# A change to a kernel

A Trainium2 kernel in raw Bass. Each change is traced through the code before it is run; then its result is given, and at the end why.

## The inputs

The reference program's inputs, by name, type and shape:

~~~text
L0_attn_x: float32 [2, 1024, 512]
L0_attn_Wq: float32 [512, 512]
L0_attn_bq: float32 [512]
L0_attn_Wk: float32 [512, 512]
L0_attn_bk: float32 [512]
L0_attn_Wv: float32 [512, 512]
L0_attn_bv: float32 [512]
L0_attn_Wo: float32 [512, 512]
L0_attn_bo: float32 [512]
L0_ffn_gate_w: float32 [1792, 512]
L0_ffn_gate_su: float32 [1792, 4]
L0_ffn_gate_sv: float32 [4, 512]
L0_ffn_up_w: float32 [1792, 512]
L0_ffn_up_su: float32 [1792, 4]
L0_ffn_up_sv: float32 [4, 512]
L0_ffn_down_w: float32 [512, 1792]
L0_ffn_down_su: float32 [512, 4]
L0_ffn_down_sv: float32 [4, 1792]
L1_attn_in_proj_w: float32 [10304, 512]
L1_attn_conv_weight: float32 [6144, 4]
L1_attn_conv_bias: float32 [6144]
L1_attn_dt_bias: float32 [64]
L1_attn_A_log: float32 [64]
L1_attn_D: float32 [64]
L1_attn_norm_weight: float32 [4096]
L1_attn_out_proj_w: float32 [512, 4096]
L1_ffn_w_gate_up: float32 [2752, 512]
L1_ffn_w_down: float32 [512, 1376]
~~~

## The kernel

This version passes the check below. Parts that the changes do not touch are left out, as marked.

~~~python
from contextlib import ExitStack
import concourse.bass as bass
from concourse import mybir
ALU = mybir.AluOpType
ACT = mybir.ActivationFunctionType
AX = mybir.AxisListType
F32 = mybir.dt.float32
F32R = mybir.dt.float32r
BF16 = mybir.dt.bfloat16
B, L, D = 2, 1024, 512
P = 128
TT = L // P
KT = D // P
HALF = 512
EPS = 1e-5
NEG = -1e30
AH, HD = 32, 16
QUAD = 4
NQ = AH // QUAD
VW = HD + 1
ROWS = 3 * HD
NF0 = 1792 // P
NF1 = (1376 + P - 1) // P
RANK = 4
MH, MP, MN, MG, MK = 64, 64, 128, 8, 4
HPG = MH // MG
GI = HPG * MP
XT = GI // P
CT = XT + 2
UNITS = 2 * MG
CPH = HALF // P
PROJ_AT = [(0, 1), (2,), (3, 4), (5,)]
SPLIT_AT = {1: (0, 1), 2: (2,), 3: (3, 4), 4: (5,)}
W_PER_G = CT + KT + XT
PROJ_PER_B = 2 * CT * MG
START = 1
ATT, PROJ, FFN0, STEPS_DT, MAMBA, FFN1, PHASES = range(7)
POST, PRE = range(2)
def build(nc, x, w_attn, qk_bias, bv, bo, w_ffn0, lr0, lr0_const, w_ffn1,
          w_mamba, w_dt, conv_par, dt_bias, a_log, d_skip, out):
    ctx = ExitStack()
    with ctx:
        def sb(name, shape, dt=F32, stack=ctx):
            return stack.enter_context(nc.sbuf_tensor(name, shape, dt))
        def sem(name):
            return ctx.enter_context(nc.semaphore(name))
        banks = ctx.enter_context(nc.psum_tensor("banks", [P, 8, HALF], F32))
        bank = [banks[:, i, :] for i in range(8)]
        X = sb("X", [P, TT, D])
        Y = sb("Y", [P, TT, D])
# ... lines 51 to 55 left out
        after = sb("after", [P, P])
        after_r = sb("after_r", [P, P], F32R)
        quarter = sb("quarter", [P, P])
        half_neg = sb("half_neg", [P, TT])
        stats = sb("stats", [P, 2, TT, 6])
# ... lines 61 to 67 left out
        with ExitStack() as s:
            V = sb("V", [P, TT, AH, VW], stack=s)
# ... lines 70 to 110 left out
        with ExitStack() as s:
            EC, WE, ED, DTH, AHI, ALO = range(6)
            tab = sb("tab", [P, 6, TT, MH], stack=s)
            d_half = sb("d_half", [P, MH], stack=s)
            with ExitStack() as s2:
# ... lines 116 to 118 left out
                wg_hi = sb("wg_hi", [P, KT, D], F32R, stack=s2)
                wg_lo = sb("wg_lo", [P, KT, D], F32R, stack=s2)
                wy_hi = sb("wy_hi", [P, XT, D], F32R, stack=s2)
                wy_lo = sb("wy_lo", [P, XT, D], F32R, stack=s2)
                cpar = sb("cpar", [P, CT * (MK + 1) + XT], stack=s2)
                gt = sb("gt", [P, 6, TT, HPG], stack=s2)
                gd = sb("gd", [P, 2, HPG], stack=s2)
                xbc = [sb(f"xbc{i}", [P, CT, HALF], stack=s2) for i in range(2)]
                carry = sb("carry", [P, CT, MK - 1], stack=s2)
                conv = [sb(f"conv{i}", [P, HALF], stack=s2) for i in range(2)]
                with ExitStack() as s3:
                    wdt_raw = sb("wdt_raw", [P, KT, MH], stack=s3)
                    wdt_hi = sb("wdt_hi", [P, KT, MH], F32R, stack=s3)
                    wdt_lo = sb("wdt_lo", [P, KT, MH], F32R, stack=s3)
                    dtb = sb("dtb", [P, MH], stack=s3)
                    alog = sb("alog", [P, MH], stack=s3)
                    neg_a = sb("neg_a", [P, MH], stack=s3)
                    dsk = sb("dsk", [P, MH], stack=s3)
                    dt_turned = sb("dt_turned", [MH, L], stack=s3)
                    dt_in = sb("dt_in", [P, TT, MH], stack=s3)
                    dt_abs = sb("dt_abs", [P, TT, MH], stack=s3)
                    dt_sp = sb("dt_sp", [P, TT, MH], stack=s3)
                    a_all = sb("a_all", [P, TT, MH], stack=s3)
                    a_r = sb("a_r", [P, TT, MH], F32R, stack=s3)
                x_tm = sb("x_tm", [P, GI], stack=s2)
                b_tm = sb("b_tm", [P, MN], stack=s2)
                cb = sb("cb", [P, P], stack=s2)
                au_hi = sb("au_hi", [P, HPG, P], F32R, stack=s2)
                au_lo = sb("au_lo", [P, HPG, P], F32R, stack=s2)
                decay = sb("decay", [P, HPG, P], stack=s2)
                xdt = sb("xdt", [P, GI], stack=s2)
                xw = sb("xw", [P, GI], stack=s2)
                xd = sb("xd", [P, GI], stack=s2)
                state = sb("state", [P, GI], stack=s2)
                g_th = sb("g_th", [P, GI], stack=s2)
                yv = sb("yv", [P, GI], stack=s2)
                ss = sb("ss", [P, 1], stack=s2)
                rg = sb("rg", [P, 1], stack=s2)
                yn = sb("yn", [P, GI], stack=s2)
                yt_hi = sb("yt_hi", [P, XT, P], F32R, stack=s2)
                yt_lo = sb("yt_lo", [P, XT, P], F32R, stack=s2)
        consts_ready = sem("consts_ready")
        phase_end = sem("phase_end")
        held_waits = sem("held_waits")
        x_in = [sem("x_in0"), sem("x_in1")]
        out_done = [sem("out_done0"), sem("out_done1")]
        var_ready, rstd_ready = [sem("post_var"), sem("pre_var")], [sem("post_rstd"), sem("pre_rstd")]
        y_normed, x_added = sem("y_normed"), sem("x_added")
        xn_ready, xt_done, xt_hi, xt_free = (sem(n) for n in ("xn_ready", "xt_done", "xt_hi", "xt_free"))
        wv_in, wv_ready, v_used = sem("wv_in"), sem("wv_ready"), sem("v_used")
        wo_in, wo_ready, at_done, at_hi, at_free, o_done, o_free = (
            sem(n) for n in ("wo_in", "wo_ready", "at_done", "at_hi", "at_free", "o_done", "o_free"))
        wqk_in, wqk_ready, wqk_used = sem("wqk_in"), sem("wqk_ready"), sem("wqk_used")
# ... lines 172 to 178 left out
        exp_done = [sem("exp_done0"), sem("exp_done1")]
        masked = [sem("masked0"), sem("masked1")]
        pv_done, ot_ready, o_zero = sem("pv_done"), sem("ot_ready"), sem("o_zero")
        F = [{n: sem(f"{n}_{i}") for n in (
# ... lines 183 to 195 left out
        xtr_done, x_tm_ready = sem("xtr_done"), sem("x_tm_ready")
        bc_done, bc_ready = sem("bc_done"), sem("bc_ready")
        au_ready, d_done, decay_ready, m_ready = (sem(n) for n in ("au_ready", "d_done", "decay_ready", "m_ready"))
        pool_x = sem("pool_x")
# ... lines 200 to 202 left out
        yt_done, yt_hi_ready, yt_ready, mo_done, mo_used = (
            sem(n) for n in ("yt_done", "yt_hi_ready", "yt_ready", "mo_done", "mo_used"))
        st_mm, state_ready, state_dec = sem("st_mm"), sem("state_ready"), sem("state_dec")
        started = [*out_done, phase_end, *exp_done, ot_ready, mt_in, gate_used, gate_done, yn_ready, yt_ready, x_tm_ready,
                   bc_ready, d_done, decay_ready, pool_x, inter_done, inter_used, intra_done, y_ready, ss_ready,
                   mo_done, mo_used, st_mm]
        block = ctx.enter_context(nc.Block())
        def held(eng, semaphore, value):
            eng.wait_ge(semaphore, value)
            eng.sem_inc(held_waits, 1)
        def leave(eng, b, phase):
            eng.drain().then_inc(phase_end, 1)
        def enter(eng, b, phase):
            held(eng, phase_end, START + b * (5 * PHASES) + 5 * phase)
        STEPS = [(s, j) for s in range(2) for j in range(CPH * (s + 1))]
        PIECES = [(h, i, s, min((i + 1) * P - s * HALF, HALF), s == i // CPH)
                  for h in range(QUAD) for i in range(TT) for s in range(i // CPH + 1)]
        NS, NP = len(STEPS), len(PIECES)
        RING = 4 * (NQ // 2) + TT + NQ * (NP + 3)
        RING_BANKS = (4, 5, 7)
        STACKED = 16 * 6 * QUAD
        AHEAD = 6
# ... lines 225 to 259 left out
        ORDER = list(attention_order())
        def m_uses(last):
            uses = []
            for c in range(TT):
                s = c // CPH
                if not (last and s == 1):
                    uses += [("proj", s * CT + ft) for ft in PROJ_AT[c % CPH]]
                uses.append(("gate", c))
            return uses
# ... lines 269 to 278 left out
                def load_qk(f):
                    if f > 0:
                        held(sp, wqk_ready, b * 8 + 2 * f)
                        held(sp, part_lo_ready, b * 16 + 4 * f)
                    sp.dma_start(wqk_raw[:], w_attn[KT + 2 * f:KT + 2 * f + 2].rearrange("n p c -> p n c")
                                 ).then_inc(wqk_in, 16)
                    sp.dma_start(qk_b[:], qk_bias[f]).then_inc(wqk_in, 16)
# ... lines 286 to 299 left out
                def put_maxima(t):
                    held(sp, mt_ready, b * NQ + t + 1)
                    for r, part in ((0, mt_hi), (1, mt_lo)):
                        at = 64 * (t % 2) + ROWS + r
                        sp.dma_start(stack_q[t // 2 % 2][at:at + 1, :, :].bitcast(F32),
                                     part[:].bitcast(F32)).then_inc(mt_in, 16)
                def ones_in(buf):
                    for row in (ROWS, ROWS + 1, 64 + ROWS, 64 + ROWS + 1):
                        sp.dma_start(stack_k[buf][row:row + 1, :, :].bitcast(F32), ones[0:QUAD * TT, :]
                                     ).then_inc(ones_rows, 16)
# ... lines 310 to 342 left out
                    def load(p, par, first):
                        t = p * 2 + par
                        if not first:
                            held(sp, f["w_ready"], (b * n + t) * 3 - 3)
                        sp.dma_start(f_raw[par][:], w[t].rearrange("m p c -> p m c")).then_inc(f[f"raw_in{par}"], 16)
                        if lowrank:
                            sp.dma_start(f_lr[par][:], lr0[t]).then_inc(f[f"raw_in{par}"], 16)
# ... lines 350 to 363 left out
                def m_load(g, at, use, first=False):
                    if not first:
                        held(sp, m_split, b * (MG * W_PER_G) + use - 1)
                    sp.dma_start(m_raw[:, at % 2, :], w_mamba[g, at]).then_inc(m_raw_in[at % 2], 16)
# ... lines 368 to 370 left out
                def m_group(g, last):
                    for n in range(CT, W_PER_G):
                        m_load(g, n, g * W_PER_G + n)
                    if not last:
                        for n in range(CT - 1):
                            m_load(g + 1, n, g * W_PER_G + (W_PER_G + n))
                        held(sp, conv_ready, b * PROJ_PER_B + g * (2 * CT) + 2 * CT)
                        held(sp, m_split, b * (MG * W_PER_G) + g * W_PER_G + W_PER_G)
                        sp.dma_start(cpar[:], conv_par[g + 1]).then_inc(cpar_in, 16)
                        m_load(g + 1, CT - 1, g * W_PER_G + (W_PER_G + CT - 1))
# ... lines 381 to 395 left out
        def _(pe):
            pe.wait_ge(consts_ready, 1)
            def three(dst, a_hi, a_lo, w_hi, w_lo, kt, first, last):
                pe.matmul(dst, a_hi(kt), w_hi(kt), start=first, stop=False)
                pe.matmul(dst, a_lo(kt), w_hi(kt), start=False, stop=False)
                return pe.matmul(dst, a_hi(kt), w_lo(kt), start=False, stop=last)
            def tokens(dst, i, w_hi, w_lo, cols=None):
                tok = slice(i * P, (i + 1) * P)
                for kt in range(KT):
                    r = three(dst, lambda k: xhi[:, k, tok], lambda k: xlo[:, k, tok],
                              lambda k: w_hi[:, k, :], lambda k: w_lo[:, k, :], kt, kt == 0, kt == KT - 1)
                return r
            def features(dst, w_hi, w_lo, s):
                tok = slice(s * HALF, (s + 1) * HALF)
                for kt in range(KT):
                    r = three(dst, lambda k: w_hi[:, k * P:(k + 1) * P], lambda k: w_lo[:, k * P:(k + 1) * P],
                              lambda k: xhi[:, k, tok], lambda k: xlo[:, k, tok], kt, kt == 0, kt == KT - 1)
                return r
            def norm_turn(e):
                for i in range(TT):
                    pe.wait_ge(xn_ready, e * TT + i + 1)
                    if i >= 2:
                        pe.wait_ge(xt_free, e * TT + i - 1)
                    for k in range(KT):
                        r = pe.transpose(bank[i % 2][:, k * P:(k + 1) * P], xn[:, i % 2, k * P:(k + 1) * P],
                                         ident[:])
                    r.then_inc(xt_done, 1)
                pe.wait_ge(xt_free, e * TT + TT)
# ... lines 424 to 442 left out
                def gate(t, par, s, first=False):
                    if s == 0:
                        pe.wait_ge(f["w_ready"], (b * n + t) * 3 + 1)
                    if not first:
                        pe.wait_ge(f["hf_done"], (b * n + t) * 2 + s - 1)
                    features(bank[2 * s][:], f_hi[par][:, 0, :], f_lo[par][:, 0, :], s).then_inc(f["g_done"], 1)
                def up(t, par, s):
                    if s == 0:
                        pe.wait_ge(f["w_ready"], (b * n + t) * 3 + 2)
                    features(bank[2 * s + 1][:], f_hi[par][:, 1, :], f_lo[par][:, 1, :], s).then_inc(f["u_done"], 1)
                def down(t, par, i, first=False):
                    if i == 0:
                        pe.wait_ge(f["w_ready"], (b * n + t) * 3 + 3)
                    if i % CPH == 0:
                        pe.wait_ge(f["h_ready"], (b * n + t) * 2 + (i // CPH + 1))
                    for i in (i, i + 1):
                        if not (first and i < 2):
                            pe.wait_ge(f["dn_used"], (b * n + t) * TT + i - 1)
                        tok = slice(i * P, (i + 1) * P)
                        three(bank[6 + i % 2][:], lambda k: h_hi[par][:, tok], lambda k: h_lo[par][:, tok],
                              lambda k: f_hi[par][:, 2, :], lambda k: f_lo[par][:, 2, :], 0, True, True
                              ).then_inc(f["dn_done"], 1)
                def step(p, par, more2, more1, first=False):
                    t = p * 2 + par
                    for q in range(4):
                        if more2 and lowrank and q < 3:
                            factor(p + 1, par, q)
                        if more1:
                            (gate if q % 2 == 0 else up)(t + 1, 1 - par, q // 2)
                        down(t, par, 2 * q, first)
# ... lines 473 to 487 left out
            with pe.Fori(0, B) as b:
# ... lines 489 to 492 left out
                for what, *arg in ORDER:
# ... lines 494 to 548 left out
                    elif what == "values":
# ... lines 550 to 555 left out
                        for p in range(2):
                            if j * P >= s * HALF:
                                pe.wait_ge(masked[p], b * (NQ * TT) + (t * TT + j + 1))
                            else:
                                pe.wait_ge(exp_done[p], START + it + 1)
# ... lines 561 to 610 left out
                def decay_sums():
                    pe.wait_ge(dt_a, b + 1)
                    for k, m in enumerate((upto, after, ones)):
                        pe.matmul(bank[5 + k][:], m[:], a_all[:].rearrange("p c h -> p (c h)"), start=True, stop=True
                                  ).then_inc(dt_cs, 1)
                def project(g, s, ft):
                    pe.wait_ge(m_split, b * (MG * W_PER_G) + g * W_PER_G + (ft + 1))
                    features(bank[ft % 2][:], wx_hi[:, ft, :], wx_lo[:, ft, :], s).then_inc(proj_done, 1)
                def bank_read(g, at, uses):
                    if at < 2:
                        pe.wait_ge(conv_ready, b * PROJ_PER_B + CT + g * (2 * CT))
                        pe.wait_ge(gate_used, START + (b * MG + g) * TT)
                        return
                    kind, n = uses[at - 2]
                    if kind == "proj":
                        pe.wait_ge(conv_ready, b * PROJ_PER_B + CT + g * (2 * CT) + (n + 1))
                    else:
                        pe.wait_ge(gate_used, START + (b * MG + g) * TT + (n + 1))
                def turn_out(it):
                    pe.wait_ge(yn_ready, START + it + 1)
                    for k in range(XT):
                        r = pe.transpose(bank[2][:, k * P:(k + 1) * P], yn[:, k * P:(k + 1) * P], ident[:])
                    r.then_inc(yt_done, 1)
                def project_out(it):
                    pe.wait_ge(yt_ready, START + it + 1)
                    for k in range(XT):
                        r = three(bank[3][:], lambda q: yt_hi[:, q, :], lambda q: yt_lo[:, q, :],
                                  lambda q: wy_hi[:, q, :], lambda q: wy_lo[:, q, :], k, k == 0, k == XT - 1)
                    r.then_inc(mo_done, 1)
                def decays(it):
                    pe.wait_ge(au_ready, it + 1)
                    pe.wait_ge(decay_ready, START + it)
                    for q in range(2):
                        h4 = slice(q * HPG // 2, (q + 1) * HPG // 2)
                        dst = bank[4 + q][:].rearrange("p (h l) -> p h l", l=P)
                        pe.matmul(dst, after_r[:], au_hi[:, h4, :], start=True, stop=False)
                        r = pe.matmul(dst, after_r[:], au_lo[:, h4, :], start=False, stop=True)
                    r.then_inc(d_done, 1)
                def m_group(g, first, last):
                    uses = m_uses(last)
                    at = 0
                    for c in range(TT):
# ... lines 653 to 662 left out
                        pe.wait_ge(mo_used, START + (it if start else it - 1))
                        pe.wait_ge(bc_ready, START + it)
                        pe.transpose(bank[3][:, 0:P], xbc[s][:, XT, ck], ident[:])
                        pe.matmul(bank[3][:, P:2 * P], xbc[s][:, XT, ck], xbc[s][:, XT + 1, ck],
                                  start=True, stop=True, skip_group_check=True).then_inc(bc_done, 1)
                        if not start:
                            decays(it)
# ... lines 670 to 687 left out
                            pe.wait_ge(x_tm_ready, START + it + 1)
                            turn_out(it - 1)
                        bank_read(g, at, uses)
                        if c == 0:
                            pe.wait_ge(m_split, b * (MG * W_PER_G) + g * W_PER_G + (CT + KT))
                        tokens(bank[at % 2][:], c, wg_hi, wg_lo).then_inc(gate_done, 1)
                        at += 1
                        pe.wait_ge(state_ready, it + 1)
                        if c == 0:
                            pe.wait_ge(inter_used, START + it)
                        pe.matmul(bank[6][:], xbc[s][:, XT + 1, ck], state[:], start=True, stop=True
                                  ).then_inc(inter_done, 1)
                        pe.wait_ge(m_ready, it + 1)
                        pe.wait_ge(pool_x, START + it + 1)
                        pe.wait_ge(ss_ready, START + it)
                        for h in range(HPG):
                            r = pe.matmul(bank[7][:, h * MP:(h + 1) * MP], decay[:, h, :], xdt[:, h * MP:(h + 1) * MP],
                                          start=True, stop=True, skip_group_check=True)
                        r.then_inc(intra_done, 1)
                        if not start:
                            if c == 1:
                                pe.wait_ge(m_split, b * (MG * W_PER_G) + g * W_PER_G + W_PER_G)
                            pe.wait_ge(bc_ready, START + it + 1)
                            project_out(it - 1)
                        if c < TT - 1:
                            pe.wait_ge(inter_used, START + it + 1)
                            pe.matmul(bank[6][:], b_tm[:], xw[:], start=True, stop=True).then_inc(st_mm, 1)
                for ft in range(CT):
                    if ft >= 2:
                        pe.wait_ge(conv_ready, b * PROJ_PER_B + ft - 1)
                    project(0, 0, ft)
                    if ft == 1:
                        decay_sums()
                        leave(pe, b, STEPS_DT)
                pe.wait_ge(dt_exp, b * 3 + 3)
                enter(pe, b, MAMBA)
                m_group(0, True, False)
                with pe.Fori(1, MG - 1) as g:
                    m_group(g, False, False)
                m_group(MG - 1, False, True)
                turn_out((b + 1) * (MG * TT) - 1)
                project_out((b + 1) * (MG * TT) - 1)
                leave(pe, b, MAMBA)
                norm_turn(b * 4 + 3)
                enter(pe, b, FFN1)
                ffn(b, 1, NF1, False)
                leave(pe, b, FFN1)
        @block.scalar
        def _(act):
            act.wait_ge(consts_ready, 1)
            def turned(src):
                return src.rearrange("p (k t) -> p k t", t=P)
            def normed_y(e):
                for i in range(TT):
                    if i % CPH == 0:
                        act.wait_ge(rstd_ready[POST], e * 2 + i // CPH + 1)
                    act.activation(Y[:, i, :], Y[:, i, :], ACT.Identity, scale=rstd[:, POST, i:i + 1],
                                   bias=shift[:, POST, i:i + 1]).then_inc(y_normed, 1)
            def normed_x(e):
                for i in range(TT + 1):
                    if i < TT:
                        if i % CPH == 0:
                            act.wait_ge(rstd_ready[PRE], e * 2 + i // CPH + 1)
                        if i >= 2:
                            act.wait_ge(xt_done, e * TT + i - 1)
                        act.activation(xn[:, i % 2, :], X[:, i, :], ACT.Identity, scale=rstd[:, PRE, i:i + 1],
                                       bias=shift[:, PRE, i:i + 1]).then_inc(xn_ready, 1)
                    if i > 0:
                        act.wait_ge(xt_done, e * TT + i)
                        act.copy(xhi[:, :, (i - 1) * P:i * P], turned(bank[(i - 1) % 2])).then_inc(xt_hi, 1)
            def ffn(b, i, n):
                f = F[i]
                def hidden(p, par, first=False):
                    for s in range(2):
                        it = (b * n + p * 2 + par) * 2 + s
                        act.wait_ge(f["g_done"], it + 1)
                        act.activation(sg[:, s, :], bank[2 * s], ACT.Silu).then_inc(f["sg_done"], 1)
                        act.wait_ge(f["hf_done"], it + 1)
                        if not first:
                            act.wait_ge(f["dn_done"], (b * n + p * 2 + par) * TT - TT)
                        act.copy(h_hi[par][:, s * HALF:(s + 1) * HALF], hf[:, s, :]).then_inc(f["hi_done"], 1)
                hidden(0, 0, True)
                hidden(0, 1, True)
# ... lines 771 to 775 left out
            with act.Fori(0, B) as b:
# ... lines 777 to 806 left out
                for i in range(TT):
                    act.wait_ge(at_done, b * TT + i + 1)
                    act.copy(xhi[:, :, i * P:(i + 1) * P], turned(bank[2 + i % 2])).then_inc(at_hi, 1)
                leave(act, b, PROJ)
                normed_y(b * 4 + 0)
# ... lines 812 to 818 left out
                def split_hi(dst, n, g):
                    act.wait_ge(m_raw_in[n % 2], (b * (MG * W_PER_G // 2) + g * (W_PER_G // 2) + n // 2) * 16 + 16)
                    raw = m_raw[:, n % 2, :]
                    if n >= CT + KT:
                        col = CT * (MK + 1) + (n - CT - KT)
                        act.activation(raw, raw, ACT.Copy, scale=cpar[:, col:col + 1])
                        act.drain()
                    act.copy(dst, raw).then_inc(m_hi, 1)
                held(act, cpar_in, (b * MG + 1) * 16)
                for n in range(2):
# ... lines 829 to 844 left out
                def before_conv(src, pi, n, s, first=False):
                    ft, par = n % CT, n % 2
                    act.wait_ge(proj_done, pi + 1)
                    if not first:
                        act.wait_ge(xbc_ready, pi - 1)
                    if not s:
                        act.copy(carry[:, ft, :], src[:, HALF - MK + 1:HALF])
                    o = ft * (MK + 1)
                    act.activation(conv[par][:], src, ACT.Identity, scale=cpar[:, o + MK - 1:o + MK],
                                   bias=cpar[:, o + MK:o + MK + 1]).then_inc(pre_ready, 1)
                def conv_tanh(pi, n, s):
                    act.wait_ge(conv_ready, pi + 1)
                    act.activation(xbc[s][:, n % CT, :], conv[n % 2][:], ACT.Tanh, scale=0.5).then_inc(cth_ready, 1)
                def turned_hi(it):
                    act.wait_ge(yt_done, it + 1)
                    act.wait_ge(mo_done, START + it)
                    act.copy(yt_hi[:], turned(bank[2])).then_inc(yt_hi_ready, 1)
                def decay_exp(it):
                    act.wait_ge(d_done, START + it + 1)
                    act.wait_ge(intra_done, START + it)
                    act.activation(decay[:].rearrange("p (a h) l -> p a (h l)", a=2), banks[:, 4:6, :], ACT.Exp
                                   ).then_inc(decay_ready, 1)
                def m_group(g, first, last):
                    uses = m_uses(last)
                    at = 0
                    p0 = b * PROJ_PER_B + g * (2 * CT) + CT
                    def more_splits(c):
                        if c == 0:
                            for k in range(2, KT):
                                split_hi(wg_hi[:, k, :], CT + k, g)
                        if c == 1:
                            for k in range(2, XT):
                                split_hi(wy_hi[:, k, :], CT + KT + k, g)
                    for c in range(TT):
                        it = (b * MG + g) * TT + c
                        start = first and c == 0
                        act.wait_ge(xtr_done, it + 1)
                        act.wait_ge(pool_x, START + it)
                        act.copy(x_tm[:], bank[2]).then_inc(x_tm_ready, 1)
                        if not start:
                            decay_exp(it)
                        turned_yet = start
                        while uses[at][0] == "proj":
                            n = uses[at][1]
                            if n == CT:
                                held(act, cpar_in, (b * MG + g + 2) * 16)
                            s1 = 1 if n < CT else 0
                            before_conv(bank[at % 2], p0 + n, n, s1)
                            if not turned_yet:
                                turned_hi(it - 1)
                                turned_yet = True
                                more_splits(c)
                            if n % CT:
                                conv_tanh(p0 + (n - 1), n - 1, s1)
                            if n % CT == CT - 1:
                                conv_tanh(p0 + n, n, s1)
                            at += 1
                        if start:
                            decay_exp(it)
                        if not turned_yet:
                            turned_hi(it - 1)
                            more_splits(c)
                        act.wait_ge(gate_done, START + it + 1)
                        act.wait_ge(yn_ready, START + it)
                        act.activation(g_th[:], bank[at % 2], ACT.Tanh, scale=0.5).then_inc(gate_th, 1)
                        at += 1
# ... lines 911 to 945 left out
        def _(dve):
            dve.wait_ge(consts_ready, 1)
            def moments(kind, src, e, b=None):
                dve.drain()
                for h in range(2):
# ... lines 951 to 961 left out
                    dve.drain()
                    dve.tensor_scalar(neg_mean[:, kind, own], mv[:, kind, own, 0], -1.0, None, ALU.mult)
                    dve.tensor_scalar(var_eps[:, kind, own], mv[:, kind, own, 1], EPS, None, ALU.add)
                    dve.drain().then_inc(var_ready[kind], 1)
            def norm_lo(e):
                for i in range(TT):
                    dve.wait_ge(xt_hi, e * TT + i + 1)
                    dve.tensor_tensor(xlo[:, :, i * P:(i + 1) * P], bank[i % 2].rearrange("p (k t) -> p k t", t=P),
                                      xhi[:, :, i * P:(i + 1) * P].bitcast(F32), ALU.subtract).then_inc(xt_free, 1)
            def ffn(b, i, n, lowrank):
                f = F[i]
                def scale(p, par, m):
                    it = (b * n + p * 2 + par) * 3 + m
                    dve.wait_ge(f["lr_done"], it + 1)
                    dve.tensor_tensor(f_raw[par][:, m, :], f_raw[par][:, m, :], bank[4 + (3 * par + m) % 2],
                                      ALU.mult).then_inc(f["weff"], 1)
                def hidden(t, par, s):
                    it = (b * n + t) * 2 + s
                    dve.drain()
                    dve.wait_ge(f["sg_done"], it + 1)
                    dve.wait_ge(f["u_done"], it + 1)
                    dve.tensor_tensor(hf[:, s, :], sg[:, s, :], bank[2 * s + 1], ALU.mult).then_inc(f["hf_done"], 1)
                def hidden_lo(t, par, s):
                    dve.wait_ge(f["hi_done"], (b * n + t) * 2 + s + 1)
                    cols = slice(s * HALF, (s + 1) * HALF)
                    dve.tensor_tensor(h_lo[par][:, cols], hf[:, s, :], h_hi[par][:, cols].bitcast(F32),
                                      ALU.subtract).then_inc(f["h_ready"], 1)
                def gather(t, i):
                    for i in (i, i + 1):
                        dve.wait_ge(f["dn_done"], (b * n + t) * TT + (i + 1))
                        dve.tensor_tensor(Y[:, i, :], bank[6 + i % 2], Y[:, i, :], ALU.add).then_inc(f["dn_used"], 1)
                def step(p, par, more2, more1):
                    t = p * 2 + par
                    for q in range(4):
                        if more2 and lowrank and q < 3:
                            scale(p + 1, par, q)
                        if more1 and q % 2:
                            hidden(t + 1, 1 - par, q // 2)
                        gather(t, 2 * q)
                        if more1 and q % 2:
                            hidden_lo(t + 1, 1 - par, q // 2)
# ... lines 1003 to 1016 left out
            with dve.Fori(0, B) as b:
# ... lines 1018 to 1024 left out
                for what, *arg in ORDER:
# ... lines 1026 to 1059 left out
                    elif what == "maxima":
# ... lines 1061 to 1066 left out
                        src = bank[RING_BANKS[ring % 3]][0:QUAD * TT, 0:P]
                        dve.tensor_scalar(mt_hi[:], src, -1.0, None, ALU.mult)
                        dve.drain()
                        dve.scalar_tensor_tensor(out=mt_lo[:], in0=src, scalar=-1.0, in1=mt_hi[:].bitcast(F32),
                                                 op0=ALU.mult, op1=ALU.subtract
                                                 ).then_inc(mt_ready, 1)
                        dve.drain().then_inc(ring_free, 1)
# ... lines 1074 to 1080 left out
                    elif what == "turn":
# ... lines 1082 to 1088 left out
                        dve.tensor_tensor(dst, o[:, :, :, 0:HD],
                                          rsum[:].unsqueeze(3).broadcast_to([P, CPH, QUAD, HD]), ALU.mult
                                          ).then_inc(ring_free, 1)
                        ring += 1
# ... lines 1093 to 1115 left out
                def by_token(par_tile):
                    return par_tile[:].unsqueeze(1).broadcast_to([P, TT, MH])
                dve.wait_ge(dt_w_in, (b + 1) * 64)
                dve.tensor_scalar(d_half[:], dsk[:], 0.5, None, ALU.mult)
                for s in range(2):
                    dve.wait_ge(dt_turned_mm, b * 2 + s + 1)
# ... lines 1122 to 1127 left out
                dve.scalar_tensor_tensor(out=dt_sp[:], in0=dt_in[:], scalar=0.0, in1=dt_sp[:],
                                         op0=ALU.max, op1=ALU.add)
                dve.tensor_scalar(neg_a[:], neg_a[:], -1.0, None, ALU.mult)
                dve.drain()
                dve.tensor_tensor(a_all[:], dt_sp[:], by_token(neg_a), ALU.mult).then_inc(dt_a, 1)
                dve.tensor_scalar(tab[:, DTH, :, :], dt_sp[:], 0.5, None, ALU.mult)
                dve.drain()
                dve.tensor_copy(a_r[:], a_all[:])
                dve.drain()
                dve.tensor_copy(tab[:, AHI, :, :], a_r[:].bitcast(F32))
                dve.tensor_tensor(tab[:, ALO, :, :], a_all[:], a_r[:].bitcast(F32), ALU.subtract)
                dve.wait_ge(dt_exp, b * 3 + 3)
                dve.tensor_scalar(tab[:, EC, :, :], tab[:, EC, :, :], 0.5, None, ALU.mult)
                dve.scalar_tensor_tensor(out=tab[:, WE, :, :], in0=tab[:, WE, :, :], scalar=0.25, in1=dt_sp[:],
                                         op0=ALU.mult, op1=ALU.mult)
                leave(dve, b, STEPS_DT)
                def convolve(src, pi, n, s):
                    ft, par = n % CT, n % 2
                    dve.wait_ge(pre_ready, pi + 1)
                    for k in range(MK - 1):
                        lag, o = MK - 1 - k, ft * (MK + 1) + k
                        if s:
                            head = conv[par][:, 0:lag]
                            dve.scalar_tensor_tensor(out=head, in0=carry[:, ft, k:MK - 1], scalar=cpar[:, o:o + 1],
                                                     in1=head, op0=ALU.mult, op1=ALU.add)
                        rest = conv[par][:, lag:HALF]
                        r = dve.scalar_tensor_tensor(out=rest, in0=src[:, 0:HALF - lag], scalar=cpar[:, o:o + 1],
                                                     in1=rest, op0=ALU.mult, op1=ALU.add)
                        if k < MK - 2:
                            dve.drain()
                    r.then_inc(conv_ready, 1)
                def twice_silu(pi, n, s):
                    dve.wait_ge(cth_ready, pi + 1)
                    dve.scalar_tensor_tensor(out=xbc[s][:, n % CT, :], in0=xbc[s][:, n % CT, :], scalar=1.0,
                                             in1=conv[n % 2][:], op0=ALU.add, op1=ALU.mult).then_inc(xbc_ready, 1)
                def masked(it, sm):
                    dve.wait_ge(bc_done, it + 1)
                    dve.wait_ge(st_mm, START + sm)
                    dve.tensor_copy(b_tm[:], bank[3][:, 0:P])
                    dve.tensor_tensor(cb[:], bank[3][:, P:2 * P], quarter[:], ALU.mult).then_inc(bc_ready, 1)
                    dve.drain()
                    dve.wait_ge(decay_ready, START + it + 1)
                    dve.tensor_tensor(decay[:], decay[:], cb[:].unsqueeze(1).broadcast_to([P, HPG, P]), ALU.mult
                                      ).then_inc(m_ready, 1)
                def turned_lo(it):
                    dve.wait_ge(yt_hi_ready, it + 1)
                    dve.tensor_tensor(yt_lo[:], bank[2].rearrange("p (k t) -> p k t", t=P), yt_hi[:].bitcast(F32),
                                      ALU.subtract).then_inc(yt_ready, 1)
                def gather(it, c):
                    dve.wait_ge(mo_done, START + it + 1)
                    dve.tensor_tensor(Y[:, c, :], bank[3], Y[:, c, :], ALU.add).then_inc(mo_used, 1)
                def by_head(t):
                    return t.rearrange("p (h d) -> p h d", d=MP)
                def tables(g, s):
                    heads = bass.ds(g * HPG, HPG)
                    for kind in range(6):
                        dve.tensor_copy(gt[:, kind, s * CPH:(s + 1) * CPH, :],
                                        tab[:, kind, s * CPH:(s + 1) * CPH, heads])
                    dve.tensor_copy(gd[:, s, :], d_half[:, heads]).then_inc(gt_ready, 1)
                def m_group(g, first, last):
                    uses = m_uses(last)
                    at = 0
                    p0 = b * PROJ_PER_B + g * (2 * CT) + CT
                    sm = (b * MG + g) * (TT - 1)
                    held(dve, inter_done, START + (b * MG + g) * TT)
                    dve.memset(state[:], 0.0).then_inc(state_ready, 1)
                    for c in range(TT):
                        it = (b * MG + g) * TT + c
                        start = first and c == 0
                        if not start:
                            masked(it, sm + c)
                        turned = start
                        while uses[at][0] == "proj":
                            n = uses[at][1]
                            s1 = 1 if n < CT else 0
                            convolve(bank[at % 2], p0 + n, n, s1)
                            if not turned:
                                turned_lo(it - 1)
                                turned = True
                            if n % CT:
                                twice_silu(p0 + (n - 1), n - 1, s1)
                            if n % CT == CT - 1:
                                twice_silu(p0 + n, n, s1)
                            at += 1
                        if start:
                            masked(it, sm)
                        if not turned:
                            turned_lo(it - 1)
                        dve.wait_ge(gate_th, it + 1)
                        dve.scalar_tensor_tensor(out=g_th[:], in0=g_th[:], scalar=1.0, in1=bank[at % 2],
                                                 op0=ALU.add, op1=ALU.mult).then_inc(gate_used, 1)
                        at += 1
                        dve.wait_ge(inter_done, START + it + 1)
                        dve.tensor_tensor(by_head(yv[:]), by_head(bank[6]),
                                          gt[:, EC, c, :].unsqueeze(2).broadcast_to([P, HPG, MP]), ALU.mult
                                          ).then_inc(inter_used, 1)
                        dve.drain()
                        dve.wait_ge(intra_done, START + it + 1)
                        dve.tensor_tensor(yv[:], yv[:], bank[7], ALU.add)
                        dve.drain()
                        dve.wait_ge(pool_x, START + it + 1)
                        dve.tensor_tensor(yv[:], yv[:], xd[:], ALU.add).then_inc(y_ready, 1)
                        if c == 1:
                            tables(g, 1)
                        if c == TT - 2 and not last:
                            tables(g + 1, 0)
                        if not start:
                            gather(it - 1, (c - 1) % TT)
                        if c < TT - 1:
                            dve.wait_ge(st_mm, START + sm + (c + 1))
                            dve.wait_ge(state_dec, sm + (c + 1))
                            dve.tensor_tensor(state[:], state[:], bank[6], ALU.add).then_inc(state_ready, 1)
                        dve.wait_ge(rg_ready, it + 1)
                        dve.scalar_tensor_tensor(out=yn[:], in0=yv[:], scalar=rg[:], in1=g_th[:],
                                                 op0=ALU.mult, op1=ALU.mult).then_inc(yn_ready, 1)
                tables(0, 0)
                for n in range(CT):
# ... lines 1245 to 1266 left out
        def _(pool):
            pool.memset(ones[:], 1.0)
            pool.memset(half_neg[:], -0.5)
            for m, v in ((ident, 0.0), (quarter, 0.25)):
                pool.memset(m[:], v)
            pool.drain()
            def select(m, src, op, p_step, x_step, fill):
                pool.affine_select(out=m[:], in_=src[:], compare_op=op, fill=fill, base=0,
                                   pattern=[[x_step, P]], channel_multiplier=p_step)
            select(ident, ident, ALU.not_equal, 1, -1, 1.0)
            select(quarter, quarter, ALU.is_ge, -1, 1, 0.0)
            select(upto, ones, ALU.is_ge, -1, 1, 0.0)
            select(after, ones, ALU.is_gt, 1, -1, 0.0)
# ... lines 1280 to 1284 left out
            def split(hi, lo, raw):
                pool.tensor_scalar(hi, raw, 1.0, 1.0, ALU.mult, ALU.mult)
                pool.drain()
                return pool.tensor_tensor(lo, raw, hi.bitcast(F32), ALU.subtract)
            def root(kind, e, h):
                own = slice(h * CPH, (h + 1) * CPH)
                pool.wait_ge(var_ready[kind], e * 2 + h + 1)
                pool.tensor_tensor(rstd[:, kind, own], var_eps[:, kind, own], half_neg[:, 0:CPH], ALU.pow)
                pool.drain()
                pool.tensor_tensor(shift[:, kind, own], neg_mean[:, kind, own], rstd[:, kind, own], ALU.mult
                                   ).then_inc(rstd_ready[kind], 1)
            def add_normed(e, e_next):
                root(POST, e, 0)
                root(POST, e, 1)
                for i in range(TT):
                    pool.wait_ge(y_normed, e * TT + i + 1)
                    pool.tensor_tensor(X[:, i, :], X[:, i, :], Y[:, i, :], ALU.add).then_inc(x_added, 1)
                    if e_next is not None and i == CPH + 1:
                        root(PRE, e_next, 0)
                if e_next is not None:
                    root(PRE, e_next, 1)
                pool.drain()
# ... lines 1307 to 1329 left out
            with pool.Fori(0, B) as b:
# ... lines 1331 to 1339 left out
                for what, *arg in ORDER:
# ... lines 1341 to 1359 left out
                    elif what == "score" and arg[2] % 2:
                        t, n, p = arg[0], arg[1], arg[2] // 2
                        s, j = STEPS[n]
                        if j * P >= s * HALF:
                            held(pool, exp_done[p], START + b * (NQ * NS) + (t * NS + n) + 1)
                            own = probs[n % 2][:, 2 * p:2 * p + 2, 0:P]
                            pool.affine_select(out=own, in_=own, compare_op=ALU.is_ge, fill=0.0, base=0,
                                               pattern=[[0, 2], [1, P]], channel_multiplier=-1
                                               ).then_inc(masked[p], 1)
                        if (t, n, p) == (NQ - 1, NS // 2, 0):
                            held(pool, wo_in, b * 32 + 32)
# ... lines 1371 to 1384 left out
                def split_lo(hi, lo, n, g):
                    pool.wait_ge(m_hi, b * (MG * W_PER_G) + g * W_PER_G + (n + 1))
                    pool.tensor_tensor(lo, m_raw[:, n % 2, :], hi.bitcast(F32), ALU.subtract).then_inc(m_split, 1)
                def decay_terms(c, it):
                    held(pool, d_done, START + it)
                    for dst, kind in ((au_hi, AHI), (au_lo, ALO)):
                        r = pool.affine_select(out=dst[:], in_=gt[:, kind, c, :].unsqueeze(2).broadcast_to([P, HPG, P]),
                                               compare_op=ALU.is_ge, fill=0.0, base=0, pattern=[[0, HPG], [1, P]],
                                               channel_multiplier=-1)
                    r.then_inc(au_ready, 1)
                def by_head(t):
                    return t.rearrange("p (h d) -> p h d", d=MP)
                def per_head(t):
                    return t.unsqueeze(2).broadcast_to([P, HPG, MP])
                def m_group(g, first, last):
                    sm = (b * MG + g) * (TT - 1)
                    for c in range(TT):
                        it = (b * MG + g) * TT + c
                        pool.wait_ge(x_tm_ready, START + it + 1)
                        pool.wait_ge(intra_done, START + it)
                        pool.tensor_tensor(by_head(xdt[:]), by_head(x_tm[:]), per_head(gt[:, DTH, c, :]), ALU.mult)
                        if c < TT - 1:
                            pool.wait_ge(st_mm, START + sm + c)
                            pool.tensor_tensor(by_head(xw[:]), by_head(x_tm[:]), per_head(gt[:, WE, c, :]), ALU.mult)
                        pool.wait_ge(y_ready, START + it)
                        pool.tensor_tensor(by_head(xd[:]), by_head(x_tm[:]), per_head(gd[:, c // CPH, :]), ALU.mult
                                           ).then_inc(pool_x, 1)
                        if c == 1:
# ... lines 1413 to 1417 left out
                        if c < TT - 1:
                            pool.wait_ge(state_ready, it + 1)
                            pool.wait_ge(inter_done, START + it + 1)
                            pool.tensor_tensor(by_head(state[:]), by_head(state[:]), per_head(gt[:, ED, c, :]),
                                               ALU.mult).then_inc(state_dec, 1)
                            if c == CPH - 1:
                                held(pool, gt_ready, (b * MG + g) * 2 + 2)
# ... lines 1425 to 1428 left out
                        held(pool, ss_ready, START + it + 1)
                        pool.tensor_scalar(rg[:], ss[:], 4.0 / GI, 4 * EPS, ALU.mult, ALU.add)
                        pool.drain()
                        pool.tensor_tensor(rg[:], rg[:], half_neg[:, 0:1], ALU.pow).then_inc(rg_ready, 1)
# ... lines 1433 to 1458 left out
def kernel(**inputs):
# ... lines 1460 to 1463 left out
    def by_out(w):
        n = w.shape[0] // P
        return w.reshape(n, P, KT, P).transpose(0, 3, 2, 1).reshape(n, P, KT * P)
    def by_in(w):
        return w.T.reshape(-1, P, w.shape[0])
    def rows(w, n):
        return np.pad(w, ((0, n - w.shape[0]), (0, 0)))
    def everywhere(v):
        return np.broadcast_to(v[None, :], (P, v.shape[0]))
    wq, wk = by_out(a["L0_attn_Wq"]), by_out(a["L0_attn_Wk"])
    qk = np.stack([wq, wk], 1).reshape(2 * KT, P, D)
# ... lines 1475 to 1492 left out
    def channels(v):
        rest = v.shape[1:]
        return np.concatenate([v[:inner].reshape(MG, XT, P, *rest), v[inner:inner + gn].reshape(MG, 1, P, *rest),
                               v[inner + gn:].reshape(MG, 1, P, *rest)], 1)
# ... lines 1497 to 1510 left out
    for name, v in arrays.items():
        v = np.ascontiguousarray(v)
        feed[f"in_{name}"] = v
        args[name] = nc.dram_tensor(f"in_{name}", v.shape, mybir.dt.from_np(v.dtype), kind="ExternalInput").ap()
    args["out"] = nc.dram_tensor("out_y", (B, L, D), F32, kind="ExternalOutput").ap()
# ... lines 1516 to 1519 left out
~~~

## The check

Each version is built for the chip and then run in the instruction-level simulator with its race detector on. The run must end, and the outputs must be finite and agree with the reference within bounds. A version can fail by a data race, a semaphore race, a deadlock, NaN or inf, wrong values, a read of memory that it has not written, or a refusal by the build. The simulator fills memory that was never written with NaN and refuses most reads of bytes that still belong to an earlier tile. The race detector takes semaphore waits and drains, with what follows from them, as order. Queue order serves between TensorE's matmuls and transposes, except in the row-tile case below; on another engine it does not order a compute instruction's write after an earlier compute instruction's read, whatever the distance. It also counts as data races, when nothing orders them, two engines on one PSUM bank and 32-partition quadrant, reads included; two matmuls from different row tiles of one tiling mode into one bank and quadrant; and two Pool instructions in which different Q7 cores both read or both write the same 16 partitions, the cores being counted from each operand's start partition. A wait on an engine's compute instruction covers its earlier compute instructions. Most reads of SBUF or PSUM bytes last written under another tensor's name are refused, padding included.

## Change 1, to the kernel above

~~~diff
--- before.py
+++ after.py
@@ -142,7 +142,6 @@
                     a_r = sb("a_r", [P, TT, MH], F32R, stack=s3)
                 x_tm = sb("x_tm", [P, GI], stack=s2)
                 b_tm = sb("b_tm", [P, MN], stack=s2)
-                cb = sb("cb", [P, P], stack=s2)
                 au_hi = sb("au_hi", [P, HPG, P], F32R, stack=s2)
                 au_lo = sb("au_lo", [P, HPG, P], F32R, stack=s2)
                 decay = sb("decay", [P, HPG, P], stack=s2)
@@ -711,6 +710,8 @@
                             project_out(it - 1)
                         if c < TT - 1:
                             pe.wait_ge(inter_used, START + it + 1)
+                            if start:
+                                pe.wait_ge(bc_ready, START + it + 1)
                             pe.matmul(bank[6][:], b_tm[:], xw[:], start=True, stop=True).then_inc(st_mm, 1)
                 for ft in range(CT):
                     if ft >= 2:
@@ -881,6 +882,9 @@
                         act.wait_ge(xtr_done, it + 1)
                         act.wait_ge(pool_x, START + it)
                         act.copy(x_tm[:], bank[2]).then_inc(x_tm_ready, 1)
+                        act.wait_ge(bc_done, it + 1)
+                        act.wait_ge(st_mm, START + (b * MG + g) * (TT - 1) + c)
+                        act.copy(b_tm[:], bank[3][:, 0:P]).then_inc(bc_ready, 1)
                         if not start:
                             decay_exp(it)
                         turned_yet = start
@@ -1160,14 +1164,13 @@
                     dve.wait_ge(cth_ready, pi + 1)
                     dve.scalar_tensor_tensor(out=xbc[s][:, n % CT, :], in0=xbc[s][:, n % CT, :], scalar=1.0,
                                              in1=conv[n % 2][:], op0=ALU.add, op1=ALU.mult).then_inc(xbc_ready, 1)
-                def masked(it, sm):
+                def masked(it):
+                    cb = bank[3][:, P:2 * P]
                     dve.wait_ge(bc_done, it + 1)
-                    dve.wait_ge(st_mm, START + sm)
-                    dve.tensor_copy(b_tm[:], bank[3][:, 0:P])
-                    dve.tensor_tensor(cb[:], bank[3][:, P:2 * P], quarter[:], ALU.mult).then_inc(bc_ready, 1)
+                    dve.tensor_tensor(cb, cb, quarter[:], ALU.mult)
                     dve.drain()
                     dve.wait_ge(decay_ready, START + it + 1)
-                    dve.tensor_tensor(decay[:], decay[:], cb[:].unsqueeze(1).broadcast_to([P, HPG, P]), ALU.mult
+                    dve.tensor_tensor(decay[:], decay[:], cb.unsqueeze(1).broadcast_to([P, HPG, P]), ALU.mult
                                       ).then_inc(m_ready, 1)
                 def turned_lo(it):
                     dve.wait_ge(yt_hi_ready, it + 1)
@@ -1195,7 +1198,7 @@
                         it = (b * MG + g) * TT + c
                         start = first and c == 0
                         if not start:
-                            masked(it, sm + c)
+                            masked(it)
                         turned = start
                         while uses[at][0] == "proj":
                             n = uses[at][1]
@@ -1210,7 +1213,7 @@
                                 twice_silu(p0 + n, n, s1)
                             at += 1
                         if start:
-                            masked(it, sm)
+                            masked(it)
                         if not turned:
                             turned_lo(it - 1)
                         dve.wait_ge(gate_th, it + 1)
~~~

### Trace

1. The diff, hunk by hunk.
 - Allocation: the SBUF tensor `cb` [P, P] goes, which frees 512 bytes per partition.
 - PE `m_group`: on `start`, a wait `bc_ready >= START + it + 1` is added before the state matmul into bank 6, which reads `b_tm` and `xw`.
 - ACT `m_group`: after the `x_tm` copy come waits on `bc_done` (it + 1) and `st_mm` (START + sm + c), then `act.copy(b_tm[:], bank[3][:, 0:P])`, which increments `bc_ready`.
 - DVE `masked`: the `st_mm` wait and the `b_tm` copy go. The multiply by `quarter` now runs in place on bank 3 columns 128..255 and increments nothing. The `decay` multiply reads its mask from bank 3.
 - DVE `m_group`: two calls drop the `sm` argument.

2. Operand legality. `dve.tensor_tensor(cb, cb, quarter[:], ALU.mult)` has one PSUM input, one SBUF input and an fp32 PSUM output. The Trainium skill allows one PSUM tensor input per VectorE instruction and 4-byte writes there. The `decay` multiply has `decay` in SBUF and `cb` in PSUM, again one PSUM input. The local `cb` is already an AP, so `cb.unsqueeze(1)` takes the place of `cb[:].unsqueeze(1)`. ACT reads fp32 from bank 3 and writes fp32 SBUF. All operands are legal, and SBUF use falls.

3. Who fills the bytes first? PE does `pe.transpose(bank[3][:, 0:P], ...)` and then the matmul into `bank[3][:, P:2 * P]` with `.then_inc(bc_done, 1)`. The matmul completes after the transpose, since matmuls complete in program order. Both readers wait for `bc_done >= it + 1`, so neither reads unwritten bytes.

4. Does the new `bc_ready` owner leave a semaphore race? Before, DVE raised it once per chunk. Now only ACT does, once per chunk, with the value START + it + 1 after chunk it. PE waits for START + it before the bank 3 transpose of chunk it, and START + it + 1 before `project_out(it - 1)`. The counts still match with a single incrementing engine. `bc_done` gains a second waiter, which adds no increment.

5. Is there a cycle?
 - ACT at chunk it waits for `bc_done` it + 1. In the printed PE code, the transpose pair of chunk it comes before `decays(it)` and the later waits of that chunk, and needs only `mo_used` and the previous `bc_ready`. Lines 653 to 662 and 670 to 687 are left out, so their waits cannot be checked here.
 - The `st_mm` wait at b = 0, g = 0, c = 1 is START + 1, the state matmul of chunk 0. PE issues that at the end of chunk 0, before chunk 1's transposes.
 - At c = 7 it is START + 7, and the matmul of c = 6 is the seventh. At g = 1, c = 0, sm = 7 gives START + 7, already reached.
 - On `start`, the added PE wait needs ACT's copy of chunk 0, which precedes the `g_th` work of that chunk. No printed cycle appears.

6. `b_tm` hazards. The write of chunk it must follow PE's read in the previous state matmul; ACT's `st_mm` wait gives that. PE's read must follow ACT's write. For non-start chunks, PE passes `pe.wait_ge(bc_ready, START + it + 1)` before `project_out`, ahead of the state matmul. For the start chunk, the added wait supplies the same order. Formerly `m_ready` implied it, because DVE wrote both.

7. Can PE overwrite the mask in bank 3 while DVE still reads it? The next bank 3 write in a non-start chunk is `project_out(it - 1)`. Before it, PE waits for `m_ready >= it + 1`, ahead of the intra matmuls, and `m_ready` is raised by the `decay` multiply that reads the mask. For chunk 0 the next writer is chunk 1's transpose, and PE has already passed `m_ready >= 1`. This direction is closed, even though `bc_ready` no longer covers the mask.

8. Do ACT's read and DVE's gather of bank 3 overlap? `gather(it - 1)` reads bank 3 and raises `mo_used`. At chunk it + 1 PE waits for `mo_used >= START + it` before refilling the bank, and ACT's next read waits for the `bc_done` after that. DVE's gather in chunk it waits for `mo_done`, which PE raises only after `bc_ready` START + it + 1, hence after ACT's copy of chunk it. Both directions are ordered.

9. What orders ACT's `b_tm` copy against DVE's in-place multiply within one chunk? Both are in bank 3 on all 128 partitions: columns 0..127 read by ACT, 128..255 read and written by DVE.
 - Start chunk, it = 0: DVE calls `masked(it)` after the projection loop. `PROJ_AT[0]` is (0, 1), so `convolve` runs twice, each with `dve.wait_ge(pre_ready, pi + 1)`. ACT raises those `pre_ready` values in `before_conv`, after its `b_tm` copy in the queue. A wait on an engine's compute instruction covers its earlier compute instructions, so this chunk is ordered.
 - Chunk it = 1, g = 0, c = 1: `if not start: masked(it)` is DVE's first act in the chunk. DVE waits for `bc_done >= 2` and at once issues the multiply. ACT waits for `xtr_done >= 2`, `pool_x >= START + 1`, copies `x_tm`, waits for `bc_done >= 2` and `st_mm >= START + 1`, then copies from bank 3.

10. Does some earlier wait join the two at it = 1? DVE's waits before the multiply are those through chunk 0 (the last of them `rg_ready` 1, `st_mm` START + 1, `state_dec` 1) and `bc_done` 2. The PE instruction behind `bc_done` 2 precedes ACT's copy, which needs that very count, so none of these can cover the copy. In the other direction, ACT's waits reach PE's chunk 1 transposes, Pool's chunk 0 work and PE's `st_mm` of chunk 0. None needs DVE's chunk 1 multiply, which also follows `bc_done` 2. DVE's next wait, `decay_ready` START + 2, comes from `decay_exp(1)`, which ACT queues after the copy. It orders only the `decay` multiply, not the in-place one before it.

11. Disjoint columns do not help. The Trainium skill states that two different engines on one bank and 32-partition quadrant collide even at disjoint columns, and a ScalarE read against a VectorE access is among the measured pairs. The check counts the same thing. The old code had both bank 3 readers on DVE, so this pair did not exist. The same unordered pair recurs at a middle chunk such as it = 4 and at the last, it = 127.

12. Weighing. Data flow, counts, `b_tm` protection and PE's overwrite of the mask all close on printed lines. The bank 3 pair at it = 1 is unordered in both directions and repeats in every non-start chunk, on every schedule. Stale values or a hang have no support in the printed lines. The forecast is a data race: a PSUM bank conflict between ACT's `b_tm` copy and DVE's in-place multiply in bank 3, first met at chunk 1.

Verdict before the run: it fails with a data race (chance of passing: 4 in 100).

### Result

The version failed with a data race.

~~~text
PsumBankConflict: PSUM bank conflict (core 0): Activation READ(banks) and the earlier DVE WRITE(banks) both use PSUM bank 3, partitions 0-31, and nothing orders them: the earlier instruction is DVE instruction #1155 and engine Activation is only synchronized with DVE instructions through #1152.
Prior Instruction I-14342 : DVE TensorTensor wait:S[bc_done]>=R[DVE_tmp_14316] out=[dt.float32@banks_set+1664:[[4096, 128], [1, 128]]] in=[dt.float32@banks_set+1664:[[4096, 128], [1, 128]], dt.float32@quarter_set:[[128, 128], [1, 128]]] op=AluOpType.mult 
Current Instruction I-10257 : ACT TensorCopy wait:S[st_mm]>=R[Activation_tmp_10254] out=[dt.float32@b_tm_set:[[128, 128], [1, 128]]] in=[dt.float32@banks_set+1536:[[4096, 128], [1, 128]]]  update:S[bc_ready]++1
  F
~~~

## Trying a fix

Steps 9 to 11 found it. I-14342, DVE #1155, is the in-place `quarter` multiply on bank 3; I-10257 is ACT's `b_tm` copy, synchronized with DVE only through #1152. Both waited only on the same `bc_done` matmul. `masked` must wait for ACT's `bc_ready`.

~~~diff
--- before.py
+++ after.py
@@ -1167,5 +1167,5 @@
                 def masked(it):
                     cb = bank[3][:, P:2 * P]
-                    dve.wait_ge(bc_done, it + 1)
+                    dve.wait_ge(bc_ready, START + it + 1)
                     dve.tensor_tensor(cb, cb, quarter[:], ALU.mult)
                     dve.drain()
~~~

ACT's copy itself raises `bc_ready` to START + it + 1, after its own `bc_done` wait, so DVE follows both the copy and PE's fill. No cycle is added: `masked` already needs `decay_ready`, which ACT raises after that copy. The next `bc_ready` increment needs a later `bc_done`, which PE raises after waiting for the current count. PE's overwrite stays behind `m_ready`. The remaining risk is a second fault in left-out lines. Chance of passing: 92 in 100.

The patched version passed the check.

The run confirms that the new wait orders the pair and adds no deadlock in the simulator; the patched version was not run on a chip. The patch cures the fault and keeps the change's placement of the work; DVE's multiply now follows ACT's `b_tm` copy, and with it the `x_tm` copy ahead of it in ACT's queue. "Both waited only on the same `bc_done` matmul" is false: ACT also waited for `st_mm`. Nor is "must" strict: in the non-start chunks a new DVE semaphore that ACT waits for could order the pair the other way. In a start chunk that wait would deadlock as the code stands, since DVE reaches `masked` only after `convolve` has waited for `pre_ready`, which ACT raises after the copy.

## Why change 1 failed

The deciding rule is in the message and the Trainium skill's PSUM page: two engines on one bank and quadrant conflict, when nothing orders their accesses, even at disjoint columns. Before the change, DVE read both halves of bank 3 itself, so this ACT access did not exist.

On a chip, accesses that overlap in time raise `PSUM_COLLISION`, and colliding readers mostly get wrong data, so `b_tm` could be corrupted (not run).

The trace in hindsight. The forecast was right. Steps 9 to 11 decided it, and they hold. The result settles the pair and its missing order, but not the chunk number. Step 5 rested in part on left-out PE lines. The pass of the patched version, which keeps the rest of the change, shows no deadlock in the simulator there. No second fault was named.

To carry over. When one of two accesses to a PSUM bank moves to another engine, check that the waits order the two accesses, within a trip and from trip to trip, wherever they share a 32-partition quadrant, even at disjoint columns; a shared wait on the producer alone does not.
